# A change to a kernel

A Trainium2 kernel in raw Bass. Each change is traced through the code before it is run; then its result is given, and at the end why.

## The inputs

The reference program's inputs, by name, type and shape:

~~~text
L0_attn_x: float32 [4, 2048, 512]
L0_attn_ln_g: float32 [512]
L0_attn_ln_b: float32 [512]
L0_attn_W_qkv: float32 [512, 1536]
L0_attn_b_qkv: float32 [1536]
L0_attn_W_gate: float32 [512, 512]
L0_attn_b_gate: float32 [512]
L0_attn_W_proj: float32 [512, 512]
L0_attn_b_proj: float32 [512]
L0_ffn_U1: float32 [512, 128]
L0_ffn_V1: float32 [128, 2048]
L0_ffn_b1: float32 [2048]
L0_ffn_U2: float32 [2048, 128]
L0_ffn_V2: float32 [128, 512]
L0_ffn_b2: float32 [512]
~~~

## The kernel

This version passes the check below. Parts that the changes do not touch are left out, as marked.

~~~python
import concourse.bass as bass
from concourse import mybir
from contextlib import ExitStack
F32 = mybir.dt.float32
F32R = mybir.dt.float32r
ALU = mybir.AluOpType
ACT = mybir.ActivationFunctionType
AX = mybir.AxisListType
P = 128
BATCHES = 4
SEQ = 2048
DM = 512
HEAD = 32
DFF = 2048
RANK = 128
KT = DM // P
HPG = P // HEAD
FT = DFF // P
PAIRS = FT // 2
CHUNKS = BATCHES * SEQ // P
POSITIONS = SEQ // P
GROUP = 2 * P
GROUPS = CHUNKS // 2
EPS = 1e-5
NH = DM // HEAD
class Chunk:
    def __init__(self, p, off):
        self.p, self.off = p, off
        self.slot = off % 4
        self.half = off % 2
        m = 4 * p + off if isinstance(p, int) else None
        self.exists = m is None or 0 <= m < CHUNKS
        self.first = m is not None and m < BATCHES
        self.row = (p + off // 4) * P
    def done(self, per=1, i=1):
        return self.p * (4 * per) + (per * self.off + i)
    def dmas(self):
        return self.p * 16 + 16 * (self.off // 4 + 1)
class Group:
    def __init__(self, p, off):
        self.p, self.off = p, off
        g = 2 * p + off if isinstance(p, int) else None
        self.exists = g is None or 0 <= g < GROUPS
    def done(self, per=1, i=1):
        return self.p * (2 * per) + (per * self.off + i)
    def chunk(self, a):
        return Chunk(self.p, 2 * self.off + a)
def wait(eng, sem, value):
    if isinstance(value, int) and value <= 0:
        return
    eng.wait_ge(sem, value)
def steps(eng, step):
    for p in (0, 1):
        for b in range(4):
            step(p, b)
    with eng.Fori(2, POSITIONS - 1) as p:
        for b in range(4):
            step(p, b)
    for p in (POSITIONS - 1, POSITIONS):
        for b in range(4):
            step(p, b)
def block_kernel(nc, x, ln_g, ln_b, w_qkv, b_qkv, w_gate, b_gate, w_proj, b_proj,
                 u1, v1, b1, u2, v2, b2, out, carry_dram):
    ctx = ExitStack()
    with ctx:
        def sb(name, shape, dt=F32):
            return ctx.enter_context(nc.sbuf_tensor(name, shape, dt))
        def sb_over(name, over, shape, dt):
            with nc.sbuf_tensor(name, shape, F32) as first:
                pass
            return first, sb(over, shape, dt)
        def sem(name):
            return ctx.enter_context(nc.semaphore(name))
# ... lines 74 to 79 left out
        GATE, KEY, QUERY, VALUE = range(4)
# ... lines 81 to 117 left out
        h_hi = sb("h_hi", [P, 2, 2 * GROUP], F32R)
        h_full, h_lo = sb_over("h_full", "h_lo", [P, 2, 2 * GROUP], F32R)
        lnb_wide = probs[:, 0, :].rearrange("p (k n) -> p k n", k=KT)
        def bank(name):
            return ctx.enter_context(nc.psum_tensor(name, [P, DM], F32))
        ps_a = bank("ps_a")
        ps_b = bank("ps_b")
        ps_t = bank("ps_t")
        ps_c = bank("ps_c")
        ps_d = bank("ps_d")
        ps_h = [bank("ps_h0"), bank("ps_h1")]
        ps_q = bank("ps_q")
        names = """vectors_turned cols_ready stage_hi stage_lo stage_bias consts_pool state_zero query_zero
# ... lines 131 to 138 left out
            y_done x1_steps x1_small z1_ready x1b_ready tx_done x1t_hi_ready x1t_ready
            p_done pt_hi_ready pt_ready h_done h_full_ready h_hi_ready h_lo_ready
            qacc_done qt_hi_ready qt_ready result_done result_ready carry_in""".split()
        s = {n: sem(n) for n in names}
        x_in = [sem(f"x_in{i}") for i in range(4)]
# ... lines 144 to 147 left out
        wg_v = w_gate.rearrange("(k p) n -> k p n", p=P)
        tiles = [(wg_v[k, :, :], wx_hi[:, k, GATE, :], wx_lo[:, k, GATE, :], None, None) for k in range(KT)]
        for group, third in ((KEY, 1), (QUERY, 0), (VALUE, 2)):
            tiles += [(wq_v[k, :, third * DM:(third + 1) * DM], wx_hi[:, k, group, :],
                       wx_lo[:, k, group, :], k, group) for k in range(KT)]
        wp_v = w_proj.rearrange("(k p) n -> k p n", p=P)
        tiles += [(wp_v[k, :, :], wp_hi[:, k, :], wp_lo[:, k, :], None, None) for k in range(KT)]
        flat = "p k n -> p (k n)"
        tiles.append((u1.rearrange("(k p) n -> p k n", p=P), u1_hi[:, :, :].rearrange(flat),
                      u1_lo[:, :, :].rearrange(flat), None, None))
        for i in range(FT // 4):
            four = slice(4 * i, 4 * i + 4)
            tiles.append((v1[:, i * DM:(i + 1) * DM], v1_hi[:, four, :].rearrange(flat),
                          v1_lo[:, four, :].rearrange(flat), None, None))
        for i in range(FT // 4):
            four = slice(4 * i, 4 * i + 4)
            tiles.append((u2[i * DM:(i + 1) * DM, :].rearrange("(k p) n -> p k n", p=P),
                          u2_hi[:, four, :].rearrange(flat), u2_lo[:, four, :].rearrange(flat), None, None))
        tiles.append((v2, v2_hi[:, :], v2_lo[:, :], None, None))
        FIRST = 4 * KT
        early_tiles = range(FIRST, FIRST + 3)
        late_tiles = [range(FIRST + 3, FIRST + 9), range(FIRST + 9, len(tiles))]
        def stage(t):
            i = t % 6
            return x1s[:, i, :] if i < 4 else h_full[:, i - 4, :]
        with_bias = [t for t, tile in enumerate(tiles) if tile[4] is not None]
        bias_order = [KEY, QUERY, VALUE]
        bias_banks = [ps_c, ps_d, ps_h[0]]
        block = ctx.enter_context(nc.Block())
        @block.sync
        def _(sp):
            def load_x(c):
                if not c.exists:
                    return
                wait(sp, s["x1_steps"], Chunk(c.p, c.off - 4).done(3, 1))
                sp.dma_start(xs[:, c.slot, :], x[c.slot, bass.ds(c.row, P), :]).then_inc(x_in[c.slot], 16)
            def store(c):
                sp.wait_ge(s["result_ready"], c.done())
                sp.dma_start(out[c.slot, bass.ds(c.row, P), :], x1s[:, c.slot, :]).then_inc(stored[c.slot], 16)
            at = 0
# ... lines 188 to 191 left out
            def load_tiles(ts):
                for t in ts:
                    src, slot = tiles[t][0], stage(t)
                    if t >= 6:
                        sp.wait_ge(s["stage_lo"], t - 5)
                        used = sum(w <= t - 6 for w in with_bias)
                        if used:
                            sp.wait_ge(s["stage_bias"], used)
                    dst = slot if len(src.shape) == 2 else slot.rearrange("p (k n) -> p k n", k=src.shape[1])
                    sp.dma_start(dst, src).then_inc(stage_in[t % 6], 16)
            load_x(Chunk(0, 0))
            load_tiles(range(8))
            load_x(Chunk(0, 1))
            load_tiles(range(8, FIRST))
            load_x(Chunk(0, 2))
            load_tiles(range(FIRST, FIRST + 6))
            def step(p, b):
                if isinstance(p, int) and 4 * p + b < 2:
                    load_tiles((range(FIRST + 6, FIRST + 9), range(FIRST + 9, len(tiles)))[b])
                if b % 2:
                    g = Group(p, (b - 5) // 2)
                    for a in range(2):
                        if g.exists:
                            store(g.chunk(a))
                c = Chunk(p, b)
                if c.exists:
                    sp.wait_ge(s["den_steps"], c.done(6, 2))
                    sp.dma_start(carry_dram[c.slot:c.slot + 1, :], key_sums[P - 1:P, :])\
                        .then_inc(carry_out[c.slot], 16)
                after = Chunk(p, b + 1)
                if after.exists and not after.first:
                    sp.wait_ge(carry_out[c.slot], c.dmas())
                    sp.dma_start(key_sums[:, :], carry_dram[after.slot:after.slot + 1, :].broadcast_to([P, DM]))\
                        .then_inc(s["carry_in"], 16)
                load_x(Chunk(p, b + 3))
            steps(sp, step)
            for i in range(4):
                sp.wait_ge(stored[i], 16 * POSITIONS)
                sp.wait_ge(carry_out[i], 16 * POSITIONS)
        @block.gpsimd
        def _(pool):
            E = nc.gpsimd
# ... lines 234 to 247 left out
            def tiny(out_, a, b, op, sem_):
                E.tensor_tensor(out_, a, b, op).then_inc(sem_, 1)
# ... lines 250 to 266 left out
            def add_bias(c):
                if c.exists:
                    pool.wait_ge(s["z_ready"], c.done())
                    E.tensor_tensor(xs[:, c.slot, :], xs[:, c.slot, :], bias_proj[:, :], ALU.add)\
                        .then_inc(s["xb_ready"], 1)
# ... lines 272 to 276 left out
            def h_tail(g, i):
                pool.wait_ge(s["h_hi_ready"], g.done(PAIRS, i + 1))
                E.tensor_tensor(h_lo[:, i % 2, :], h_full[:, i % 2, :], h_hi[:, i % 2, :].bitcast(F32),
                                ALU.subtract).then_inc(s["h_lo_ready"], 1)
            def step(p, b):
                n, c, d = Chunk(p, b), Chunk(p, b - 1), Chunk(p, b - 2)
                ffn = Group(p, (b - 3) // 2) if b % 2 else Group(p, (b - 4) // 2)
                pairs = range(4) if b % 2 else range(4, 8)
                if d.exists:
                    pool.wait_ge(s["z1_ready"], d.done())
                    E.tensor_tensor(x1s[:, d.slot, :], x1s[:, d.slot, :], bias_out[:, :], ALU.add)\
                        .then_inc(s["x1b_ready"], 1)
                if c.exists:
                    if c.first:
                        pool.wait_ge(s["query_zero"], 2)
                    if d.exists:
                        pool.wait_ge(s["x1b_ready"], d.done())
                    if Chunk(p, b + 1).exists:
                        pool.wait_ge(s["x_small"], Chunk(p, b + 1).done(6, 6))
                    elif n.exists:
                        pool.wait_ge(s["x1_small"], d.done(2, 2))
                    for j in range(HPG):
                        rows = slice(HEAD * j, HEAD * (j + 1))
                        pool.wait_ge(s["query_bd_hi_ready"], c.done(HPG, j + 1))
                        if j:
                            pool.wait_ge(s["query_bd_ready"], c.done(HPG, j))
                        E.tensor_tensor(query_bd_lo[rows, :, j, :], query_t[rows, :, :],
                                        query_bd_hi[rows, :, j, :].bitcast(F32), ALU.subtract)\
                            .then_inc(s["query_bd_ready"], 1)
                    pool.wait_ge(s["query_bd_ready"], c.done(HPG, HPG))
                if ffn.exists and b % 2 == 0:
                    h_tail(ffn, pairs[0])
                if n.exists:
                    eps_wide = eps_col[:, :].broadcast_to([P, DM])
                    pool.wait_ge(s["key_steps"], n.done(3, 3))
                    E.tensor_tensor(keys[:, n.half, :], keys[:, n.half, :], eps_wide, ALU.add)\
                        .then_inc(s["key_ready"], 1)
                    pool.wait_ge(s["query_steps"], n.done(3, 3))
                    E.tensor_tensor(queries[:, :], queries[:, :], eps_wide, ALU.add)\
                        .then_inc(s["query_ready"], 1)
                if ffn.exists:
                    if b % 2:
                        h_tail(ffn, pairs[0])
                    h_tail(ffn, pairs[1])
                add_bias(Chunk(p, b + 1))
                if n.exists:
                    pool.wait_ge(s["key_hi_ready"], n.done())
                    E.tensor_tensor(key_lo[:, :], keys[:, n.half, :], key_hi[:, :].bitcast(F32),
                                    ALU.subtract).then_inc(s["key_lo_ready"], 1)
                if ffn.exists:
                    h_tail(ffn, pairs[2])
                    h_tail(ffn, pairs[3])
                if c.exists:
                    pool.wait_ge(s["x1_steps"], c.done(3, 3))
                    wait(pool, s["z1_ready"], d.done())
                    tiny(small1[:, 0:1], moments1[:, 1:2], eps_col[:, :], ALU.add, s["x1_small"])
                    pool.wait_ge(s["x1_small"], c.done(2, 1))
                    tiny(small1[:, 1:2], small1[:, 0:1], minus_half[:, :], ALU.pow, s["x1_small"])
                small_stats(Chunk(p, b + 2))
            steps(pool, step)
        @block.scalar
        def _(act):
            E = nc.scalar
# ... lines 340 to 344 left out
            def z_head(c):
                if c.exists:
                    act.wait_ge(s["tz_done"], c.done())
                    E.activation(zt_hi[:, :, :].rearrange(flat), ps_t[:, :], ACT.Copy)\
                        .then_inc(s["zt_hi_ready"], 1)
            def tile_heads(ts):
                for t in ts:
                    _, hi, _, k, _ = tiles[t]
                    act.wait_ge(stage_in[t % 6], 16 * (t // 6 + 1))
                    scale = 1.0 if k is None else g_cols[:, k:k + 1]
                    E.activation(hi, stage(t), ACT.Copy, scale=scale).then_inc(s["stage_hi"], 1)
# ... lines 356 to 359 left out
            for group, third in ((KEY, 1), (QUERY, 0), (VALUE, 2)):
                act.dma_start(bias[:, group, :], b_row[:, third * DM:(third + 1) * DM].broadcast_to([P, DM]))\
                    .then_inc(s["biases"], 16)
            tile_heads(range(6, FIRST))
            act.dma_start(bias_proj[:, :], b_proj.rearrange("(a n) -> a n", a=1).broadcast_to([P, DM]))\
                .then_inc(s["late_biases"], 16)
            act.dma_start(bias_out[:, :], b2.rearrange("(a n) -> a n", a=1).broadcast_to([P, DM]))\
                .then_inc(s["late_biases"], 16)
            def gelu(g, i):
                act.wait_ge(s["h_done"], g.done(PAIRS, i + 1))
                for a in range(2):
                    last = E.activation(h_full[:, i % 2, a * GROUP:(a + 1) * GROUP],
                                        ps_h[i % 2][:, a * GROUP:(a + 1) * GROUP], ACT.Gelu_apprx_tanh,
                                        bias=b1_cols[:, 2 * i + a:2 * i + a + 1])
                last.then_inc(s["h_full_ready"], 1)
            def step(p, b):
                n, c, d = Chunk(p, b), Chunk(p, b - 1), Chunk(p, b - 2)
                ffn = Group(p, (b - 3) // 2) if b % 2 else Group(p, (b - 4) // 2)
                pairs = range(4) if b % 2 else range(4, 8)
                if c.exists:
                    act.wait_ge(s["tq_done"], c.done())
                    E.activation(query_t.rearrange(flat), ps_t[:, :], ACT.Copy)\
                        .then_inc(s["query_t_ready"], 1)
                if n.exists:
                    act.wait_ge(s["gate_evac"], n.done())
                    E.activation(gate[:, :], gate[:, :], ACT.Sigmoid, accum_out=gate_sum[:, :])\
                        .then_inc(s["gate_sig"], 1)
                if isinstance(p, int) and 4 * p + b == 0:
                    tile_heads(early_tiles)
                if d.exists:
                    act.wait_ge(s["tx_done"], d.done())
                    E.activation(x1t_hi[:, :, d.half * P:(d.half + 1) * P],
                                 ps_t[:, :].rearrange("p (k n) -> p k n", k=KT), ACT.Copy)\
                        .then_inc(s["x1t_hi_ready"], 1)
                if c.exists:
                    if c.first:
                        act.wait_ge(s["query_zero"], 2)
                    act.wait_ge(s["query_t_ready"], c.done())
                    for j in range(HPG):
                        rows = slice(HEAD * j, HEAD * (j + 1))
                        E.activation(query_bd_hi[rows, :, j, :], query_t[rows, :, :], ACT.Copy)\
                            .then_inc(s["query_bd_hi_ready"], 1)
                if c.exists:
                    act.wait_ge(s["tk_done"], c.done())
                    E.activation(key_t_hi[:, :, :].rearrange(flat), ps_t[:, :], ACT.Copy)\
                        .then_inc(s["key_t_hi_ready"], 1)
                if b % 2 and ffn.exists:
                    act.wait_ge(s["p_done"], ffn.done())
                    E.activation(pt_hi[:, :], ps_c[:, 0:GROUP], ACT.Copy).then_inc(s["pt_hi_ready"], 1)
                if ffn.exists and b % 2 == 0:
                    gelu(ffn, pairs[0])
                if ffn.exists and b % 2:
                    gelu(ffn, pairs[0])
                if ffn.exists:
                    gelu(ffn, pairs[1])
                if n.exists:
                    act.wait_ge(s["key_ready"], n.done())
                    if c.exists:
                        act.wait_ge(s["scores_done"], c.done(KT, 2))
                        act.wait_ge(s["query_bd_ready"], c.done(HPG, HPG))
                    E.activation(key_hi[:, :], keys[:, n.half, :], ACT.Copy).then_inc(s["key_hi_ready"], 1)
                if ffn.exists:
                    gelu(ffn, pairs[2])
                if c.exists:
                    act.wait_ge(s["ot_done"], c.done())
                    E.activation(ot_hi[:, :, :].rearrange(flat), ps_b[:, :], ACT.Copy)\
                        .then_inc(s["ot_hi_ready"], 1)
                z_head(Chunk(p, b + 1))
                if ffn.exists:
                    gelu(ffn, pairs[3])
                    if b % 2 == 0:
                        act.wait_ge(s["qacc_done"], ffn.done())
                        E.activation(qt_hi[:, :], ps_q[:, 0:GROUP], ACT.Copy).then_inc(s["qt_hi_ready"], 1)
                if isinstance(p, int) and 4 * p + b < 2:
                    tile_heads(late_tiles[b])
            steps(act, step)
        @block.vector
        def _(dve):
            E = nc.vector
            def x_stats_wait(c):
                if c.exists:
                    dve.wait_ge(x_in[c.slot], c.dmas())
                    wait(dve, s["x_small"], Chunk(c.p, c.off - 4).done(6, 6))
            def x_stats(c):
                if c.exists:
                    E.bn_stats(stats[:, c.slot, :], xs[:, c.slot, :]).then_inc(s["x_stats"], 1)
            def x_moments(c):
                if c.exists:
                    E.bn_aggr(moments[:, c.slot, :], stats[:, c.slot, :]).then_inc(s["x_stats"], 1)
            def x_norm(c):
                if c.exists:
                    dve.wait_ge(s["x_small"], c.done(6, 2))
                    before = Chunk(c.p, c.off - 3)
                    if before.exists:
                        dve.wait_ge(s["tx_done"], before.done())
                    E.tensor_scalar(zs[:, :], xs[:, c.slot, :], moments[:, c.slot, 0:1], small[:, c.slot, 1:2],
                                    ALU.subtract, ALU.mult).then_inc(s["z_ready"], 1)
            for half in (query_bd_hi, query_bd_lo):
                E.memset(half[:, :, :, :].rearrange("p k j n -> p (k j n)").bitcast(F32), 0.0)\
                    .then_inc(s["query_zero"], 1)
            E.memset(state_bd[:, :, :, :].rearrange("p b k n -> p (b k n)"), 0.0).then_inc(s["state_zero"], 1)
            def first_stats(m):
                x_stats_wait(Chunk(0, m))
                x_stats(Chunk(0, m))
                dve.wait_ge(s["x_stats"], 2 * m + 1)
                x_moments(Chunk(0, m))
# ... lines 466 to 468 left out
            def z_tail(c):
                if c.exists:
                    dve.wait_ge(s["zt_hi_ready"], c.done())
                    E.tensor_tensor(zt_lo[:, :, :].rearrange(flat), ps_t[:, :],
                                    zt_hi[:, :, :].rearrange(flat).bitcast(F32), ALU.subtract)\
                        .then_inc(s["zt_ready"], 1)
            def tile_tails(ts):
                for t in ts:
                    _, hi, lo, k, _ = tiles[t]
                    dve.wait_ge(s["stage_hi"], t + 1)
                    if k is None:
                        E.tensor_tensor(lo, stage(t), hi.bitcast(F32), ALU.subtract)\
                            .then_inc(s["stage_lo"], 1)
                    else:
                        E.scalar_tensor_tensor(out=lo, in0=stage(t), scalar=g_cols[:, k:k + 1],
                                               in1=hi.bitcast(F32), op0=ALU.mult, op1=ALU.subtract)\
                            .then_inc(s["stage_lo"], 1)
            tile_tails(range(KT))
            z_tail(Chunk(0, 0))
            tile_tails(range(KT, 10))
            first_stats(1)
            tile_tails(range(10, FIRST))
            dve.wait_ge(s["biases"], 16 * 4)
            for i, group in enumerate(bias_order):
                dve.wait_ge(s["stage_bias"], KT * (i + 1))
                ps = bias_banks[i]
                E.tensor_tensor(bias[:, group, :], ps[:, :], bias[:, group, :], ALU.add)\
                    .then_inc(s["bias_ready"], 1)
            dve.wait_ge(s["bias_ready"], 3)
            def squared_relu(n, done, chain, ps, group, dst, between=lambda: None):
                dve.wait_ge(done, n.done())
                E.scalar_tensor_tensor(out=dst, in0=ps[:, :], scalar=small[:, n.slot, 4:5],
                                       in1=bias[:, group, :], op0=ALU.mult, op1=ALU.add).then_inc(chain, 1)
                dve.wait_ge(chain, n.done(3, 1))
                E.scalar_tensor_tensor(out=dst, in0=dst, scalar=gate_scale[:, 1:2], in1=gate[:, :],
                                       op0=ALU.mult, op1=ALU.mult).then_inc(chain, 1)
                between()
                dve.wait_ge(chain, n.done(3, 2))
                E.scalar_tensor_tensor(out=dst, in0=dst, scalar=0.0, in1=dst, op0=ALU.max, op1=ALU.mult)\
                    .then_inc(chain, 1)
            def h_head(g, i):
                dve.wait_ge(s["h_full_ready"], g.done(PAIRS, i + 1))
                E.tensor_copy(h_hi[:, i % 2, :], h_full[:, i % 2, :]).then_inc(s["h_hi_ready"], 1)
            def step(p, b):
                n, c, d = Chunk(p, b), Chunk(p, b - 1), Chunk(p, b - 2)
                ffn = Group(p, (b - 3) // 2) if b % 2 else Group(p, (b - 4) // 2)
                pairs = range(4) if b % 2 else range(4, 8)
                def x1t_tail():
                    if d.exists:
                        dve.wait_ge(s["x1t_hi_ready"], d.done())
                        part = slice(d.half * P, (d.half + 1) * P)
                        E.tensor_tensor(x1t_lo[:, :, part], ps_t[:, :].rearrange("p (k n) -> p k n", k=KT),
                                        x1t_hi[:, :, part].bitcast(F32), ALU.subtract).then_inc(s["x1t_ready"], 1)
                if n.exists:
                    dve.wait_ge(s["gate_done"], n.done())
                    E.tensor_tensor(gate[:, :], ps_b[:, :], bias[:, GATE, :], ALU.add)\
                        .then_inc(s["gate_evac"], 1)
                    dve.wait_ge(s["gate_sig"], n.done())
                    E.tensor_scalar(gate_scale[:, 0:1], gate_sum[:, :], 1.0 / DM, EPS, ALU.mult, ALU.add)\
                        .then_inc(s["gate_scale_ready"], 1)
# ... lines 529 to 531 left out
                    dve.wait_ge(s["x_small"], n.done(6, 6))
                    squared_relu(n, s["key_done"], s["key_steps"], ps_a, KEY, keys[:, n.half, :],
                                 x1t_tail)
                else:
                    x1t_tail()
                if isinstance(p, int) and 4 * p + b == 0:
                    tile_tails(early_tiles)
                if b % 2:
                    g = Group(p, (b - 5) // 2)
                    for a in range(2):
                        if g.exists:
                            r = g.chunk(a)
                            ps = (ps_d, ps_c)[a]
                            dve.wait_ge(s["result_done"], g.done(2, a + 1))
                            dve.wait_ge(s["x1b_ready"], r.done())
                            E.tensor_tensor(x1s[:, r.slot, :], ps[:, :], x1s[:, r.slot, :], ALU.add)\
                                .then_inc(s["result_ready"], 1)
                if n.exists:
                    if c.exists:
                        dve.wait_ge(s["tq_done"], c.done())
                    squared_relu(n, s["query_done"], s["query_steps"], ps_b, QUERY, queries[:, :])
                x_norm(Chunk(p, b + 1))
                if c.exists:
                    dve.wait_ge(s["key_t_hi_ready"], c.done())
                    E.tensor_tensor(key_t_lo[:, :, :].rearrange(flat), ps_t[:, :],
                                    key_t_hi[:, :, :].rearrange(flat).bitcast(F32), ALU.subtract)\
                        .then_inc(s["key_t_ready"], 1)
                if b % 2 and ffn.exists:
                    dve.wait_ge(s["pt_hi_ready"], ffn.done())
                    E.tensor_tensor(pt_lo[:, :], ps_c[:, 0:GROUP], pt_hi[:, :].bitcast(F32), ALU.subtract)\
                        .then_inc(s["pt_ready"], 1)
                if ffn.exists and b % 2 == 0:
                    h_head(ffn, pairs[0])
                if n.exists:
                    dve.wait_ge(s["value_done"], n.done())
                    E.scalar_tensor_tensor(out=values[:, n.half, :], in0=ps_a[:, :],
                                           scalar=small[:, n.slot, 4:5], in1=bias[:, VALUE, :],
                                           op0=ALU.mult, op1=ALU.add).then_inc(s["value_ready"], 1)
                if ffn.exists and b % 2:
                    h_head(ffn, pairs[0])
                if ffn.exists:
                    h_head(ffn, pairs[1])
                if c.exists:
                    for ft in range(KT):
                        ps = (ps_c, ps_d)[ft % 2]
                        dve.wait_ge(s["scores_done"], c.done(KT, ft + 1))
                        E.tensor_tensor(probs[:, ft % 2, :].rearrange("p (j t) -> p j t", j=HPG),
                                        ps[:, :].rearrange("p (j t) -> p j t", j=HPG),
                                        causal.unsqueeze(1).broadcast_to([P, HPG, P]), ALU.mult)\
                            .then_inc(s["probs_ready"], 1)
                        if ft == 1 and ffn.exists:
                            h_head(ffn, pairs[2])
                    dve.wait_ge(s["state_done"], c.done())
                    for j in range(HPG):
                        q = slice(HEAD * j, HEAD * (j + 1))
                        mine = state_bd[q, c.slot, :, q]
                        new = ps_c[:, :].rearrange("p (k n) -> p k n", k=KT)[q, :, q]
                        last = E.tensor_tensor(mine, new, mine, ALU.add)
                    last.then_inc(s["state_ready"], 1)
                    dve.wait_ge(s["ot_hi_ready"], c.done())
                    E.tensor_tensor(ot_lo[:, :, :].rearrange(flat), ps_b[:, :],
                                    ot_hi[:, :, :].rearrange(flat).bitcast(F32), ALU.subtract)\
                        .then_inc(s["ot_ready"], 1)
                elif ffn.exists:
                    h_head(ffn, pairs[2])
                z_tail(Chunk(p, b + 1))
                if ffn.exists:
                    h_head(ffn, pairs[3])
                if n.exists:
                    den_steps = s["den_steps"]
                    dve.wait_ge(s["sums_done"], n.done())
                    if c.exists:
                        dve.wait_ge(carry_out[c.slot], c.dmas())
                    if n.first:
                        E.tensor_copy(key_sums[:, :], ps_b[:, :]).then_inc(den_steps, 1)
                    else:
                        dve.wait_ge(s["carry_in"], Chunk(n.p, n.off - 4).done(16, 16))
                        E.tensor_tensor(key_sums[:, :], ps_b[:, :], key_sums[:, :], ALU.add).then_inc(den_steps, 1)
                    dve.wait_ge(den_steps, n.done(6, 1))
                    dve.wait_ge(s["query_ready"], n.done())
# ... lines 612 to 642 left out
                if c.exists:
                    dve.wait_ge(s["x1_small"], c.done(2, 2))
                    after = Chunk(p, b + 1)
                    if after.exists:
                        dve.wait_ge(s["tz_done"], after.done())
                    elif d.exists:
                        dve.wait_ge(s["tx_done"], d.done())
                    E.tensor_scalar(zs[:, :], x1s[:, c.slot, :], moments1[:, 0:1], small1[:, 1:2],
                                    ALU.subtract, ALU.mult).then_inc(s["z1_ready"], 1)
                x_moments(ahead)
                if ffn.exists and b % 2 == 0:
                    dve.wait_ge(s["qt_hi_ready"], ffn.done())
                    E.tensor_tensor(qt_lo[:, :], ps_q[:, 0:GROUP], qt_hi[:, :].bitcast(F32), ALU.subtract)\
                        .then_inc(s["qt_ready"], 1)
                if isinstance(p, int) and 4 * p + b < 2:
                    tile_tails(late_tiles[b])
            steps(dve, step)
        @block.tensor
        def _(pe):
            E = nc.tensor
            def product(ps, weights, moving, start=True, stop=True):
                last = len(weights) - 1
                for i, ((wh, wl), (mh, ml)) in enumerate(zip(weights, moving)):
                    E.matmul(ps, wh, mh, start=start and i == 0, stop=False)
                    E.matmul(ps, wh, ml, start=False, stop=False)
                    mm = E.matmul(ps, wl, mh, start=False, stop=stop and i == last)
                return mm
            def transpose4(src, done):
                for k in range(KT):
                    mm = E.transpose(ps_t[:, k * P:(k + 1) * P], src[:, k * P:(k + 1) * P], ident[:, :])
                mm.then_inc(done, 1)
            def project(group, ps, done):
                product(ps[:, :], [(zt_hi[:, k, :], zt_lo[:, k, :]) for k in range(KT)],
                        [(wx_hi[:, k, group, :], wx_lo[:, k, group, :]) for k in range(KT)]).then_inc(done, 1)
            pe.wait_ge(s["vectors"], 48)
# ... lines 678 to 680 left out
            def bias_products(i):
                if i == 0:
                    pe.wait_ge(s["wide"], KT)
                for t in with_bias[KT * i:KT * (i + 1)]:
                    k = tiles[t][3]
                    pe.wait_ge(stage_in[t % 6], 16 * (t // 6 + 1))
                    E.matmul(bias_banks[i][:, :], lnb_wide[:, k, :], stage(t), start=k == 0, stop=k == KT - 1)\
                        .then_inc(s["stage_bias"], 1)
            def tz(c):
                if not c.exists:
                    return
                pe.wait_ge(s["z_ready"], c.done())
                before = Chunk(c.p, c.off - 2)
                if before.exists:
                    pe.wait_ge(s["key_t_ready"], before.done())
                transpose4(zs, s["tz_done"])
            tz(Chunk(0, 0))
            def h_pair(g, i):
                if i == 0:
                    pe.wait_ge(s["pt_ready"], g.done())
                if i >= 2:
                    pe.wait_ge(s["h_full_ready"], g.done(PAIRS, i - 1))
                else:
                    wait(pe, s["h_full_ready"], Group(g.p, g.off - 1).done(PAIRS, PAIRS - 1 + i))
                for a in range(2):
                    j = 2 * i + a
                    mm = product(ps_h[i % 2][:, a * GROUP:(a + 1) * GROUP], [(v1_hi[:, j, :], v1_lo[:, j, :])],
                                 [(pt_hi[:, :], pt_lo[:, :])])
                mm.then_inc(s["h_done"], 1)
            def q_pair(g, i):
                pe.wait_ge(s["h_lo_ready"], g.done(PAIRS, i + 1))
                if i == 0:
                    wait(pe, s["qt_ready"], Group(g.p, g.off - 1).done())
                cols = [slice(a * GROUP, (a + 1) * GROUP) for a in range(2)]
                mm = product(ps_q[:, 0:GROUP], [(u2_hi[:, 2 * i + a, :], u2_lo[:, 2 * i + a, :]) for a in range(2)],
                             [(h_hi[:, i % 2, q], h_lo[:, i % 2, q]) for q in cols],
                             start=i == 0, stop=i == PAIRS - 1)
                if i == PAIRS - 1:
                    mm.then_inc(s["qacc_done"], 1)
            def step(p, b):
                n, c, d = Chunk(p, b), Chunk(p, b - 1), Chunk(p, b - 2)
                ffn = Group(p, (b - 3) // 2) if b % 2 else Group(p, (b - 4) // 2)
                result = Group(p, (b - 5) // 2) if b % 2 else None
                pairs = range(4) if b % 2 else range(4, 8)
                if n.exists:
                    pe.wait_ge(s["zt_ready"], n.done())
# ... lines 727 to 732 left out
                    project(GATE, ps_b, s["gate_done"])
                    if not c.exists:
                        bias_products(2)
                        pe.wait_ge(s["stage_lo"], 2 * KT)
# ... lines 737 to 743 left out
                if n.exists:
                    if d.exists:
                        pe.wait_ge(s["x1_steps"], d.done(3, 1))
                    project(KEY, ps_a, s["key_done"])
                    if not c.exists:
                        pe.wait_ge(s["stage_lo"], FIRST)
                if d.exists:
                    pe.wait_ge(s["z1_ready"], d.done())
                    if c.exists:
                        pe.wait_ge(s["query_t_ready"], c.done())
                    else:
                        pe.wait_ge(s["key_t_ready"], d.done())
                    transpose4(zs, s["tx_done"])
                if result is not None and result.exists:
                    pe.wait_ge(s["qt_ready"], result.done())
                    for a in range(2):
                        cols = slice(a * P, (a + 1) * P)
                        ps = (ps_d, ps_c)[a]
                        before = d if d.exists else Chunk(0, CHUNKS - 1)
                        if a == 0:
                            pe.wait_ge(s["probs_ready"], before.done(KT, KT))
                        else:
                            pe.wait_ge(s["state_ready"], before.done())
                        product(ps[:, :], [(qt_hi[:, cols], qt_lo[:, cols])], [(v2_hi[:, :], v2_lo[:, :])])\
                            .then_inc(s["result_done"], 1)
                if n.exists:
                    pe.wait_ge(s["gate_evac"], n.done())
                    project(QUERY, ps_b, s["query_done"])
                if c.exists:
                    if d.exists:
                        pe.wait_ge(s["x1t_ready"], d.done())
                    else:
                        pe.wait_ge(s["query_t_ready"], c.done())
                    pe.wait_ge(s["key_ready"], c.done())
                    transpose4(keys[:, c.half, :], s["tk_done"])
                if b % 2 and ffn.exists:
                    if isinstance(p, int) and p == 0:
                        pe.wait_ge(s["stage_lo"], len(tiles))
                    pe.wait_ge(s["x1t_ready"], d.done())
                    pe.wait_ge(s["state_ready"], d.done())
                    if result.exists:
                        pe.wait_ge(s["result_ready"], result.chunk(1).done())
                    product(ps_c[:, 0:GROUP], [(u1_hi[:, k, :], u1_lo[:, k, :]) for k in range(KT)],
                            [(x1t_hi[:, k, :], x1t_lo[:, k, :]) for k in range(KT)]).then_inc(s["p_done"], 1)
                if ffn.exists and b % 2 == 0:
                    h_pair(ffn, pairs[0])
                if n.exists:
                    pe.wait_ge(s["key_steps"], n.done(3, 1))
                    project(VALUE, ps_a, s["value_done"])
                if ffn.exists and b % 2:
                    h_pair(ffn, pairs[0])
                if ffn.exists:
                    h_pair(ffn, pairs[1])
                if c.exists:
                    if n.exists:
                        pe.wait_ge(s["query_steps"], n.done(3, 1))
                    else:
                        pe.wait_ge(s["den_steps"], c.done(6, 1))
                    if not c.first:
                        pe.wait_ge(s["state_ready"], Chunk(c.p, c.off - 4).done())
                    def earlier(fts):
                        if not c.first:
                            for ft in fts:
                                E.matmul(ps_b[:, ft * P:(ft + 1) * P], state_bd[:, c.slot, ft, :],
                                         query_t[:, ft, :], start=ft == 0, stop=False, skip_group_check=True)
                    def scores(ft):
                        ps = (ps_c, ps_d)[ft % 2]
                        if ft >= 2:
                            pe.wait_ge(s["probs_ready"], c.done(KT, ft - 1))
                        else:
                            if result is not None and result.exists:
                                pe.wait_ge(s["result_ready"], result.chunk(1 - ft).done())
                            if b % 2 and ffn.exists and ft == 0:
                                pe.wait_ge(s["pt_ready"], ffn.done())
                            if d.exists:
                                if ft == 0:
                                    pe.wait_ge(s["state_ready"], d.done())
                                else:
                                    pe.wait_ge(s["probs_ready"], d.done(KT, KT))
                        product(ps[:, :], [(key_t_hi[:, ft, :], key_t_lo[:, ft, :])],
                                [(query_bd_hi[:, ft, :, :].rearrange("p j t -> p (j t)"),
                                  query_bd_lo[:, ft, :, :].rearrange("p j t -> p (j t)"))])\
                            .then_inc(s["scores_done"], 1)
                    def mix(ft):
                        pe.wait_ge(s["probs_ready"], c.done(KT, ft + 1))
                        for j in range(HPG):
                            h = ft * HPG + j
                            mm = E.matmul(ps_b[HEAD * j:HEAD * (j + 1), ft * P:(ft + 1) * P],
                                          values[:, c.half, h * HEAD:(h + 1) * HEAD],
                                          probs[:, ft % 2, j * P:(j + 1) * P],
                                          start=c.first and ft == 0, stop=True,
                                          tile_position=(0, HEAD * j), skip_group_check=True)
                        return mm
                    earlier((0, 1))
                    pe.wait_ge(s["query_bd_ready"], c.done(HPG, HPG))
# ... lines 839 to 844 left out
                if ffn.exists:
                    q_pair(ffn, pairs[0])
                    h_pair(ffn, pairs[2])
                if c.exists:
                    scores(2)
                    mix(1)
                if ffn.exists:
                    q_pair(ffn, pairs[1])
                if c.exists:
                    scores(3)
                    mix(2)
                    pe.wait_ge(s["probs_ready"], c.done(KT, 3))
                    for ft in range(KT):
                        cols = slice(ft * P, (ft + 1) * P)
                        mm = E.matmul(ps_c[:, cols], keys[:, c.half, cols], values[:, c.half, cols],
# ... lines 860 to 873 left out
                if c.exists:
                    if c.first:
                        pe.wait_ge(s["stage_lo"], FIRST + KT)
                    pe.wait_ge(s["ot_ready"], c.done())
                    if n.exists:
# ... lines 879 to 886 left out
_INS = ['L0_attn_x', 'L0_attn_ln_g', 'L0_attn_ln_b', 'L0_attn_W_qkv', 'L0_attn_b_qkv', 'L0_attn_W_gate',
        'L0_attn_b_gate', 'L0_attn_W_proj', 'L0_attn_b_proj', 'L0_ffn_U1', 'L0_ffn_V1', 'L0_ffn_b1',
        'L0_ffn_U2', 'L0_ffn_V2', 'L0_ffn_b2']
def kernel(**inputs):
# ... lines 891 to 896 left out
    for name in _INS:
        a = _np.ascontiguousarray(inputs[name])
        arrays[name] = a
        args.append(nc.dram_tensor(name, a.shape, _mybir.dt.from_np(a.dtype), kind="ExternalInput").ap())
    out = nc.dram_tensor("out", (BATCHES, SEQ, DM), _mybir.dt.float32, kind="ExternalOutput").ap()
    carry_dram = nc.dram_tensor("carry_rows", (BATCHES, DM), _mybir.dt.float32, kind="Internal").ap()
# ... lines 903 to 906 left out
~~~

## The check

Each version is built for the chip and then run in the instruction-level simulator with its race detector on. The run must end, and the outputs must be finite and agree with the reference within bounds. A version can fail by a data race, a semaphore race, a deadlock, NaN or inf, wrong values, a read of memory that it has not written, or a refusal by the build. The simulator fills memory that was never written with NaN and refuses most reads of bytes that still belong to an earlier tile.

## Change 1, to the kernel above

~~~diff
--- before.py
+++ after.py
@@ -49,6 +49,8 @@
     if isinstance(value, int) and value <= 0:
         return
     eng.wait_ge(sem, value)
+def is_last(p):
+    return isinstance(p, int) and p == POSITIONS
 def steps(eng, step):
     for p in (0, 1):
         for b in range(4):
@@ -166,7 +168,7 @@
         tiles.append((v2, v2_hi[:, :], v2_lo[:, :], None, None))
         FIRST = 4 * KT
         early_tiles = range(FIRST, FIRST + 3)
-        late_tiles = [range(FIRST + 3, FIRST + 9), range(FIRST + 9, len(tiles))]
+        late_tiles = [range(FIRST + 3, FIRST + 9), range(FIRST + 9, FIRST + 12), range(FIRST + 12, len(tiles))]
         def stage(t):
             i = t % 6
             return x1s[:, i, :] if i < 4 else h_full[:, i - 4, :]
@@ -304,7 +306,7 @@
                                         query_bd_hi[rows, :, j, :].bitcast(F32), ALU.subtract)\
                             .then_inc(s["query_bd_ready"], 1)
                     pool.wait_ge(s["query_bd_ready"], c.done(HPG, HPG))
-                if ffn.exists and b % 2 == 0:
+                if ffn.exists and b % 2 == 0 and not is_last(p):
                     h_tail(ffn, pairs[0])
                 if n.exists:
                     eps_wide = eps_col[:, :].broadcast_to([P, DM])
@@ -314,7 +316,7 @@
                     pool.wait_ge(s["query_steps"], n.done(3, 3))
                     E.tensor_tensor(queries[:, :], queries[:, :], eps_wide, ALU.add)\
                         .then_inc(s["query_ready"], 1)
-                if ffn.exists:
+                if ffn.exists and not is_last(p):
                     if b % 2:
                         h_tail(ffn, pairs[0])
                     h_tail(ffn, pairs[1])
@@ -323,7 +325,7 @@
                     pool.wait_ge(s["key_hi_ready"], n.done())
                     E.tensor_tensor(key_lo[:, :], keys[:, n.half, :], key_hi[:, :].bitcast(F32),
                                     ALU.subtract).then_inc(s["key_lo_ready"], 1)
-                if ffn.exists:
+                if ffn.exists and not is_last(p):
                     h_tail(ffn, pairs[2])
                     h_tail(ffn, pairs[3])
                 if c.exists:
@@ -430,7 +432,7 @@
                     if b % 2 == 0:
                         act.wait_ge(s["qacc_done"], ffn.done())
                         E.activation(qt_hi[:, :], ps_q[:, 0:GROUP], ACT.Copy).then_inc(s["qt_hi_ready"], 1)
-                if isinstance(p, int) and 4 * p + b < 2:
+                if isinstance(p, int) and 4 * p + b < 3:
                     tile_heads(late_tiles[b])
             steps(act, step)
         @block.vector
@@ -506,13 +508,19 @@
                 dve.wait_ge(chain, n.done(3, 2))
                 E.scalar_tensor_tensor(out=dst, in0=dst, scalar=0.0, in1=dst, op0=ALU.max, op1=ALU.mult)\
                     .then_inc(chain, 1)
-            def h_head(g, i):
+            def h_head(g, i, tail=False):
                 dve.wait_ge(s["h_full_ready"], g.done(PAIRS, i + 1))
                 E.tensor_copy(h_hi[:, i % 2, :], h_full[:, i % 2, :]).then_inc(s["h_hi_ready"], 1)
+                if tail:
+                    dve.wait_ge(s["h_hi_ready"], g.done(PAIRS, i + 1))
+                    dve.wait_ge(s["h_lo_ready"], g.done(PAIRS, i))
+                    E.tensor_tensor(h_lo[:, i % 2, :], h_full[:, i % 2, :], h_hi[:, i % 2, :].bitcast(F32),
+                                    ALU.subtract).then_inc(s["h_lo_ready"], 1)
             def step(p, b):
                 n, c, d = Chunk(p, b), Chunk(p, b - 1), Chunk(p, b - 2)
                 ffn = Group(p, (b - 3) // 2) if b % 2 else Group(p, (b - 4) // 2)
                 pairs = range(4) if b % 2 else range(4, 8)
+                last = is_last(p)
                 def x1t_tail():
                     if d.exists:
                         dve.wait_ge(s["x1t_hi_ready"], d.done())
@@ -541,7 +549,7 @@
                     for a in range(2):
                         if g.exists:
                             r = g.chunk(a)
-                            ps = (ps_d, ps_c)[a]
+                            ps = (ps_c, ps_d)[a]
                             dve.wait_ge(s["result_done"], g.done(2, a + 1))
                             dve.wait_ge(s["x1b_ready"], r.done())
                             E.tensor_tensor(x1s[:, r.slot, :], ps[:, :], x1s[:, r.slot, :], ALU.add)\
@@ -561,16 +569,16 @@
                     E.tensor_tensor(pt_lo[:, :], ps_c[:, 0:GROUP], pt_hi[:, :].bitcast(F32), ALU.subtract)\
                         .then_inc(s["pt_ready"], 1)
                 if ffn.exists and b % 2 == 0:
-                    h_head(ffn, pairs[0])
+                    h_head(ffn, pairs[0], last)
                 if n.exists:
                     dve.wait_ge(s["value_done"], n.done())
                     E.scalar_tensor_tensor(out=values[:, n.half, :], in0=ps_a[:, :],
                                            scalar=small[:, n.slot, 4:5], in1=bias[:, VALUE, :],
                                            op0=ALU.mult, op1=ALU.add).then_inc(s["value_ready"], 1)
                 if ffn.exists and b % 2:
-                    h_head(ffn, pairs[0])
+                    h_head(ffn, pairs[0], last)
                 if ffn.exists:
-                    h_head(ffn, pairs[1])
+                    h_head(ffn, pairs[1], last)
                 if c.exists:
                     for ft in range(KT):
                         ps = (ps_c, ps_d)[ft % 2]
@@ -580,7 +588,7 @@
                                         causal.unsqueeze(1).broadcast_to([P, HPG, P]), ALU.mult)\
                             .then_inc(s["probs_ready"], 1)
                         if ft == 1 and ffn.exists:
-                            h_head(ffn, pairs[2])
+                            h_head(ffn, pairs[2], last)
                     dve.wait_ge(s["state_done"], c.done())
                     for j in range(HPG):
                         q = slice(HEAD * j, HEAD * (j + 1))
@@ -593,10 +601,10 @@
                                     ot_hi[:, :, :].rearrange(flat).bitcast(F32), ALU.subtract)\
                         .then_inc(s["ot_ready"], 1)
                 elif ffn.exists:
-                    h_head(ffn, pairs[2])
+                    h_head(ffn, pairs[2], last)
                 z_tail(Chunk(p, b + 1))
                 if ffn.exists:
-                    h_head(ffn, pairs[3])
+                    h_head(ffn, pairs[3], last)
                 if n.exists:
                     den_steps = s["den_steps"]
                     dve.wait_ge(s["sums_done"], n.done())
@@ -654,7 +662,7 @@
                     dve.wait_ge(s["qt_hi_ready"], ffn.done())
                     E.tensor_tensor(qt_lo[:, :], ps_q[:, 0:GROUP], qt_hi[:, :].bitcast(F32), ALU.subtract)\
                         .then_inc(s["qt_ready"], 1)
-                if isinstance(p, int) and 4 * p + b < 2:
+                if isinstance(p, int) and 4 * p + b < 3:
                     tile_tails(late_tiles[b])
             steps(dve, step)
         @block.tensor
@@ -758,9 +766,9 @@
                     pe.wait_ge(s["qt_ready"], result.done())
                     for a in range(2):
                         cols = slice(a * P, (a + 1) * P)
-                        ps = (ps_d, ps_c)[a]
+                        ps = (ps_c, ps_d)[a]
                         before = d if d.exists else Chunk(0, CHUNKS - 1)
-                        if a == 0:
+                        if a:
                             pe.wait_ge(s["probs_ready"], before.done(KT, KT))
                         else:
                             pe.wait_ge(s["state_ready"], before.done())
@@ -782,7 +790,7 @@
                     pe.wait_ge(s["x1t_ready"], d.done())
                     pe.wait_ge(s["state_ready"], d.done())
                     if result.exists:
-                        pe.wait_ge(s["result_ready"], result.chunk(1).done())
+                        pe.wait_ge(s["result_ready"], result.chunk(0).done())
                     product(ps_c[:, 0:GROUP], [(u1_hi[:, k, :], u1_lo[:, k, :]) for k in range(KT)],
                             [(x1t_hi[:, k, :], x1t_lo[:, k, :]) for k in range(KT)]).then_inc(s["p_done"], 1)
                 if ffn.exists and b % 2 == 0:
@@ -812,7 +820,7 @@
                             pe.wait_ge(s["probs_ready"], c.done(KT, ft - 1))
                         else:
                             if result is not None and result.exists:
-                                pe.wait_ge(s["result_ready"], result.chunk(1 - ft).done())
+                                pe.wait_ge(s["result_ready"], result.chunk(ft).done())
                             if b % 2 and ffn.exists and ft == 0:
                                 pe.wait_ge(s["pt_ready"], ffn.done())
                             if d.exists:
~~~

### Trace

1. The hunks, in order.
- `is_last(p)` is added: true only for the Python int 16 (POSITIONS = 16).
- `late_tiles` gets three ranges. With FIRST = 16 and 30 tiles these are 19..24, 25..27 and 28..29.
- Pool: four `h_tail` calls, in three guarded places, are skipped when `is_last(p)`. Touches `h_lo`, `h_full`, `h_hi`, `h_lo_ready`.
- ACT and DVE: the late tile calls run for 4p+b < 3. Touches `x1s`/`h_full` stages, `stage_hi`, `stage_lo`.
- DVE: `h_head` gains `tail`, which waits on `h_hi_ready` and `h_lo_ready`, then writes `h_lo` and increments `h_lo_ready`.
- DVE `step`: `last = is_last(p)` is passed to every `h_head` call.
- DVE and PE: the result pair moves from (`ps_d`, `ps_c`) to (`ps_c`, `ps_d`); the guarding waits change with it.
- PE: the wait before the U1 product becomes `result.chunk(0)`, and `scores(ft)` waits on `result.chunk(ft)`.

2. Late tiles. SP still issues 22..24 in step 0 and 25..29 in step 1. Tiles 28 and 29 wait for `stage_lo` ≥ 23 and 24, which the DVE tails at the end of step 0 reach. Their stages are 28 % 6 = 4 and 29 % 6 = 5, that is `h_full[:, 0]` and `h_full[:, 1]`. Could a gelu overwrite them before the tails read them? The first gelu is in step 3 and waits for `h_done`. The PE gets there only after `pe.wait_ge(s["stage_lo"], len(tiles))`, 30, so both tails have finished. The U2 and V2 reads sit behind the same wait. Tiles 25..27 in `x1s` slots 1..3 keep their old place at the end of step 1. Closed.

3. Result banks. For a = 0 the PE writes `ps_c` after `state_ready` of `before`, which is the last DVE read of `ps_c` in the previous step. For a = 1 it writes `ps_d` after `probs_ready` (KT, KT), the read for ft = 3, held in `(ps_c, ps_d)[1]`. DVE reads `(ps_c, ps_d)[a]` after `result_done`. The U1 product into `ps_c` waits for `result.chunk(0)`, the `ps_c` result. `scores(0)` waits for chunk 0 and `scores(1)`, in `ps_d`, for chunk 1. All match.

4. Final steps for the banks. At p = 16, b = 1 the result is group 30; at b = 3 it is group 31, with no scores in between. Does anything order DVE's read of `ps_d` at b = 1 before the PE's write at b = 3? The PE waits for `qt_ready` of group 31, incremented by DVE in b = 2, after that read in the DVE queue. The Trainium skill's PSUM page calls the VectorE queue strict FIFO, and the later DVE op follows the read. Closed.

5. Moving the tails to DVE at p = 16. At b = 0 `ffn` is group 30 with pairs 4..7; at b = 1 group 31 with pairs 0..3; at b = 2 group 31 with pairs 4..7. Pool's last tail is group 30 pair 3 at p = 15, b = 3, bringing `h_lo_ready` to 30·8 + 4 = 244. DVE's first tail waits `g.done(PAIRS, i)` = 16·16 + (−16 + 4) = 244, then makes 245. The counts meet, and the two incrementers are ordered at the handover. Pool's 244 needs only DVE work from p = 15, so there is no cycle.

6. Overlay. `sb_over` closes the F32 tensor `h_full` before it allocates `h_lo`, so the construction is evidently meant to give both the same bytes. The tail is then in place: h_full − h_hi over h_full. DVE waits for `h_hi_ready` (i + 1) before it, so its own copy has read `h_full`. Gelu i reuses the half after `h_done` of i, which follows `q_pair(i − 2)` on the PE as far as the printed order shows; the lines placing the last pairs are left out. Intended p = 16 behaviour holds on the printed lines.

7. The value of `last` where it is used. It is set at the top of DVE `step`. Is it unchanged at each `h_head` call? Calls for pairs[0] and pairs[1] come before any reassignment. Where `c` exists, the call for pairs[2] is inside the `ft` loop, also before it. Then, under `if c.exists`, the state update has
`last = E.tensor_tensor(mine, new, mine, ALU.add)` followed by `last.then_inc(s["state_ready"], 1)`.
This is the same local name in the same function. Next comes `h_head(ffn, pairs[3], last)`. There `last` holds an instruction object, on which `.then_inc` is called, not a bool. Nothing printed makes such an object false, and an ordinary Python object is true, so `if tail:` is taken in steps that are not p = 16.

8. First trip with this effect. At p = 0, b = 0..2, `ffn` is Group(0, −2), (0, −1), (0, −1), none of which exists. At b = 3 `ffn` is Group(0, 0), `c` is chunk 2 and exists, and pairs are 0..3. For i = 3 DVE runs:
- wait `h_full_ready` ≥ 4; copy to `h_hi[:, 1]`; `h_hi_ready` becomes 4;
- wait `h_hi_ready` ≥ 4 and `h_lo_ready` ≥ 3;
- write `h_lo[:, 1]` from `h_full[:, 1]` and `h_hi[:, 1]`; increment `h_lo_ready`.

Pool at p = 0 is not `is_last`, so it also runs `h_tail(ffn, pairs[3])`: wait `h_hi_ready` ≥ 4, then write the same `h_lo[:, 1]` and increment `h_lo_ready`.

9. Does anything order these two writes? Pool waits only for the DVE copy, not for DVE's subtraction. DVE waits for `h_lo_ready` ≥ 3, supplied by Pool's pair 2, not by Pool's pair 3. Neither waits for the other's pair 3 write. The overview page of the Trainium skill says engines run in parallel and synchronize only through semaphores. So two engines write the same bytes unordered: a data race. With the overlay each one's write also collides with the other's read of `h_full[:, 1]`.

10. Follow-on effects. `q_pair(3)` waits `h_lo_ready` ≥ 4, which either increment can meet: a semaphore race too. The count reaches 5 after group 0 pair 3, so the wait of pair 4 (≥ 5) can pass early. In-place double subtraction would give h_full − 2·h_hi, which is wrong. The same happens in loop steps, for example p = 5, b = 1, where `c` exists and pairs[3] is 3. At p = 16 the true value is intended, so nothing differs there.

11. Ranking. The memory accesses of step 8 come before their own increments and before the PE wait that mixes them. The unordered write pair on `h_lo[:, 1]` exists on every schedule, at the first FFN step. The semaphore race is a close second, and wrong values follow. The tile and bank changes hold up. The forecast is a failure by data race between DVE and Pool at p = 0, b = 3, caused by `last` being rebound before `h_head(ffn, pairs[3], last)`.

Verdict before the run: it fails with a data race (chance of passing: 3 in 100).

### Result

The version failed with a data race.

~~~text
RaceCondition: Single-core race (core 0)
READ(h_full) without proper synchronization with prior op WRITE(h_lo) which is Pool instruction #85, but this READ is only synchronized with Pool instructions through #84.
Prior Instruction I-514 :  PL TensorTensor wait:S[h_hi_ready]>=4 out=[dt.float32r@h_lo_set+512:[[1024, 128], [1, 512]]] in=[dt.float32@h_full_set+512:[[1024, 128], [1, 512]], dt.float32@h_hi_set+512:[[1024, 128], [1, 512]]] op=AluOpType.subtract  update:S[h_lo_ready]++1
Current Instruction I-2312 : DVE TensorTensor wait:S[h_lo_ready]>=3 out=[dt.float32r@h_lo_set+512:[[1024, 128], [1, 512]]] in=[dt.float32@h_full_set+512:[[1024, 128], [1, 512]], dt.float32@h_hi_set+512:[[1024, 128], [1, 512]]] op=AluOpType.subtract  update:S[h_lo_ready]++1
~~~

## Trying a fix

Steps 7 to 9 found it: Pool I-514 (#85, `h_hi_ready` ≥ 4) and DVE I-2312 (`h_lo_ready` ≥ 3, covering Pool only through #84) are the duplicated pair 3. The state update needs its own name, so `last` keeps its flag.

~~~diff
--- before.py
+++ after.py
@@ -595,6 +595,6 @@
                         mine = state_bd[q, c.slot, :, q]
                         new = ps_c[:, :].rearrange("p (k n) -> p k n", k=KT)[q, :, q]
-                        last = E.tensor_tensor(mine, new, mine, ALU.add)
-                    last.then_inc(s["state_ready"], 1)
+                        update = E.tensor_tensor(mine, new, mine, ALU.add)
+                    update.then_inc(s["state_ready"], 1)
                     dve.wait_ge(s["ot_hi_ready"], c.done())
                     E.tensor_tensor(ot_lo[:, :, :].rearrange(flat), ps_b[:, :],
~~~

With `last` still a bool at `h_head(ffn, pairs[3], last)`, DVE subtracts only at p = 16, where Pool skips its tails, so each `h_lo` half has one writer. The rename alters no instruction or count. The remaining risk is what the early stop hid: the handover at 244, the swapped result banks or the late tiles. Recounting the printed waits finds these in order, though left-out lines remain unchecked. Chance of passing: 91 in 100.

The patched version passed the check.

The pass confirms that the rename cures the fault; the patched version was not run on a chip. It adds no wait and gives up nothing of the change. The bank swap, late tiles and handover were tested only together. "The rename alters no instruction or count" is false against the failing version: it removes DVE's surplus `h_lo` subtractions and increments before p = 16. No other printed line of DVE's `step` rebinds `last`.

## Why change 1 failed

A function's local name holds its latest assignment, so a flag lasts only until the next one; this comes from the code. Engines are ordered only by semaphores, as the Trainium skill says. In the earlier kernel no flag existed, and Pool alone wrote `h_lo`. A chip could be harmed too (not run): two subtractions in turn would give h_full − 2·h_hi, and surplus increments could let `q_pair` start early.

The trace in hindsight. The forecast was right, and for the real cause: steps 7 to 9 decided it. The handover count of step 5 recomputes as 30·8 + 4 = 256 − 16 + 4 = 244, but "needs only DVE work" is too narrow: Pool's queue also waits on ACT there, at `key_hi_ready`, and the DVE copies need ACT's gelus, which need the PE. In step 1 the Pool guards cover five `h_tail` call lines, of which four run in a step. Step 6 took the overlay from `sb_over` as evident, and the message confirms it. Its remark on the last `q_pair` calls rested on left-out lines; the pass of the patched version supports it in the simulator. That pass likewise found no fault in the bank swap or the late tiles. The semaphore race of step 10, which this run did not report, would come from the same extra increments, which the patched version does not make. Step 10's "nothing differs there" for p = 16 is true of the flag only: 61 surplus increments, one in each step from p = 0, b = 3 to p = 15, b = 3, would leave `h_lo_ready` ahead, so the handover wait for 244 could pass early.

To carry over. When a change adds a flag as a local of a long function, search the rest of that function for any assignment to the same name between the flag's setting and each use, nested conditionals included. Then check which engines write the guarded buffer if the flag is wrongly true, and whether any does if it is wrongly false.
